# A change to a kernel

A Trainium2 kernel in raw Bass. Each change is traced through the code before it is run; then its result is given, and at the end why.

## The inputs

From the reference program:

~~~python
kernel_name = 'mk_gnn_resnorm_d2_gnn_r8_43d098'
~~~

The reference program's inputs, by name, type and shape:

~~~text
x: float32 [6250, 128]
src: int32 [100000]
dst: int32 [100000]
edge_attr_64: float32 [100000, 64]
edge_weight: float32 [100000]
L0_gnn_Wm: float32 [257, 128]
L0_gnn_bm: float32 [128]
L0_gnn_W1: float32 [256, 128]
L0_gnn_b1: float32 [128]
L0_gnn_W2: float32 [128, 128]
L0_gnn_b2: float32 [128]
L1_gnn_node_att_W: float32 [3, 128, 128]
L1_gnn_rel_att_W: float32 [3, 128, 128]
L1_gnn_rel_att_W1: float32 [3, 64, 128]
L1_gnn_rel_att_b1: float32 [3, 128]
L1_gnn_rel_att_W2: float32 [3, 128]
L1_gnn_rel_att_b2: float32 [3]
L1_gnn_node_fc_W: float32 [128, 128]
L1_gnn_node_fc_b: float32 [128]
L1_gnn_edge_fc_W: float32 [64, 64]
L1_gnn_edge_fc_b: float32 [64]
L1_gnn_out_fc_W: float32 [256, 128]
L1_gnn_out_fc_b: float32 [128]
L1_gnn_gate_W: float32 [128, 1]
L1_gnn_gate_b: float32 [1]
~~~

## The kernel

This version passes the check below. Parts that the changes do not touch are left out, as marked.

~~~python
from contextlib import ExitStack
import concourse.bass as bass
from concourse import mybir
F32 = mybir.dt.float32
I32 = mybir.dt.int32
BF16 = mybir.dt.bfloat16
F32R = mybir.dt.float32r
ALU = mybir.AluOpType
ACT = mybir.ActivationFunctionType
X = mybir.AxisListType.X
P = 128
N, E, D, DE, M = 6250, 100000, 128, 64, 3
# ... lines 13 to 17 left out
GJ = 4
NG = 8
# ... lines 20 to 28 left out
ROOT = float(2.0 ** 50)
PAD_DST = 8191
SRC, DST, ST, FIRST, START = 0, P, 2 * P, 3 * P, 3 * P + 1
TW = 3 * P + 8
EP = 784
EC = EP * P
PG = EP // GJ
G4 = GJ * P
EPS = 1e-5
MINIT = -(-(NT - TAIL * GJ) // IJ)
MAXIT = -(-(NT + -(-N // W) - TAIL * GJ) // IJ)
assert MAXIT * IJ + TAIL * GJ <= JP and NBLK == CB * NCH and NT < PAD_DST
GATE_BANKS = (7, 0, 1, 2, 3, 4)
class Count:
    def __init__(self, eng, sem, base=0):
        self.eng, self.sem, self.base, self.n = eng, sem, base, 0
    def add(self, ins):
        self.n += 1
        ins.then_inc(self.sem, 1)
        return self.n
    def wait(self, n=None):
        self.eng.wait_ge(self.sem, self.base + (self.n if n is None else n))
    def link(self, ins):
        self.add(ins)
        self.wait()
class Semaphores:
    def __init__(self, nc):
        self.nc, self.open, self.ended = nc, [], []
    def __call__(self, *names):
        got = [self.nc.alloc_semaphore(n) for n in names]
        self.open += got
        return got
    def kept(self, *names):
        return [self.nc.alloc_semaphore(n) for n in names]
    def clear_ended(self):
        for s in self.ended:
            self.nc.gpsimd.sem_clear(s)
    def phase_over(self):
        for s in self.ended:
            self.nc.release_semaphore(s)
        self.open, self.ended = [], self.open
def tensors(nc, ctx):
    def sb(name, shape, dt=F32):
        return ctx.enter_context(nc.sbuf_tensor(name, shape, dt))
    t = {}
    t["shift_ident"] = sb("shift_ident", [P, 1 + P])
    t["ident"], t["shift"] = t["shift_ident"][:, 1:1 + P], t["shift_ident"][:, 0:P]
    t["one"] = sb("one", [P, 1])
    t["iota_w"] = sb("iota_w", [P, W])
    t["nit"] = sb("nit", [P, 2], I32)
    t["src_col"] = sb("src_col", [P, JP], I32)
    t["rel_col"] = sb("rel_col", [P, JP])
    t["iota_r"] = sb("iota_r", [P, P])
    t["iota_c"] = sb("iota_c", [P, NBLK])
    t["end_idx"] = sb("end_idx", [P, NBLK], I32)
    t["tile_of_job"] = sb("tile_of_job", [P, JC], I32)
    t["hT"] = sb("hT", [P, ACCW])
    t["has_n"] = sb("has_n", [P, NBLK])
    t["gate_n"] = sb("gate_n", [P, NBLK])
    t["acc"] = sb("acc", [P, 5, ACCW])
    t["gate_col"] = sb("gate_col", [P, M, JP])
    late = Carve(t["src_col"][:, :].bitcast(F32))
    t["wout"], t["outb"], t["gb"] = late((1 + M) * P), late(P), late(1)
    t["banks"] = ctx.enter_context(nc.psum_tensor("banks", [P, 8, 512], F32))
    t["psum"] = [t["banks"][:, i, :] for i in range(8)]
# ... lines 94 to 99 stand in the diff
    def __call__(self, cols, dt=F32, parts=P):
        words = cols if dt in (F32, I32) else -(-cols // 2)
        ap = self.region[0:parts, self.at:self.at + words]
        self.at += words
        assert self.at <= self.region.shape[1], self.at
        return ap if dt == F32 else ap.bitcast(dt)
class RunsInput:
    def __init__(self, nc, ctx, new_sems, t):
        (self.edges_loaded, self.weights_loaded, self.x_loaded, self.out_weights_loaded, self.tables_stored) = new_sems.kept(
            "b_edges_loaded", "b_weights_loaded", "b_x_loaded", "b_out_weights_loaded", "b_tables_stored")
        self.gathered = new_sems.kept(*[f"b_gathered{s}" for s in range(RG)])
        self.ca = ca = region(nc, ctx, "b_region", 8190)
        self.cb = cb = Carve(t["acc"][:, 2:5, :].rearrange("p a b -> p (a b)"))
        self.H = cb(HB * ST16 * P).rearrange("p (k f) -> p k f", f=P)
        self.rows = cb(RG * G4).rearrange("p (s j f) -> p s j f", s=RG, j=GJ)
        self.idx, self.wgt, self.rst = ca(EP, I32), ca(EP), ca(EP)
        self.sideI = ca(4, I32)
        self.weT, self.w1, self.be = ca(2 * DE, parts=DE), ca(M * P, parts=DE), ca(1, parts=DE)
        self.b1, self.w2 = ca(M), ca(M)
        self.wwb = ca(P)
        self.wd, self.w1a, self.w1b, self.w2n = ca(P), ca(P), ca(P), ca(P)
        self.bm, self.hb1 = ca(1), ca(1)
        self.b2r = ca(P)
        ow = Carve(t["gate_col"][:, :, :].rearrange("p a b -> p (a b)"))
        self.att, self.rel = ow(M * P), ow(M * P)
        self.o1, self.o2, self.wout = ow(P), ow(P), ow((1 + M) * P)
    def load_edges(self, sp, i):
        by_part = lambda ap, off: ap[off:off + EC].rearrange("(p k) -> p k", p=P)
        for to, src in ((self.idx, by_part(i["src"], 0)), (self.rst.bitcast(I32), by_part(i["dst"], 1)),
                        (self.sideI[:, 0:2], by_part(i["dst"], 0)[:, 0:2]),
                        (self.sideI[:, 2:4], by_part(i["dst"], 1 + EP)[:, 0:2]), (self.wgt, by_part(i["w"], 0))):
            sp.dma_start(to, src).then_inc(self.edges_loaded, 16)
    def load_feature_weights(self, sp, i):
        for to, src in ((self.wwb, i["ww"].partition_broadcast(P)), (self.weT[:, 0:DE], i["weT"]),
                        (self.weT[:, DE:2 * DE], i["weT"]),
                        (self.w1.rearrange("d (m f) -> d m f", m=M), i["w1"].rearrange("m d f -> d m f")),
                        (self.be, i["be"]), (self.hb1, i["b1"]), (self.b1, i["b1T"]), (self.w2, i["w2T"])):
            sp.dma_start(to, src).then_inc(self.weights_loaded, 16)
    def load_out_weights(self, sp, i):
        for to, src in ((self.att.rearrange("p (m f) -> p m f", m=M), i["attT"].rearrange("m j d -> j m d")),
                        (self.rel.rearrange("p (m f) -> p m f", m=M), i["relT"].rearrange("m j d -> j m d")),
                        (self.o1, i["outW"][0:D, :]), (self.o2, i["outW"][D:2 * D, :])):
            sp.dma_start(to, src).then_inc(self.out_weights_loaded, 16)
    def load_node_weights(self, sp, i):
        for to, src in ((self.wd, i["Wm"][0:D, :]), (self.w1a, i["W1"][0:D, :]), (self.w1b, i["W1"][D:2 * D, :]),
                        (self.w2n, i["W2"]), (self.bm, i["bm"]), (self.b2r, i["b2v"].partition_broadcast(P))):
            sp.dma_start(to, src).then_inc(self.x_loaded, 16)
    def gather(self, pool, d, g, j):
        s, k = g % RG, g * GJ + j
        pool.indirect_dma_start(self.rows[:, s, j, :], None, d["B"],
                                bass.IndirectOffsetOnAxis(self.idx[:, k:k + 1], 0)).then_inc(self.gathered[s], 16)
def phase_tables(nc, new_sems, t, i, d, runs):
    with ExitStack() as ctx:
        (ld, ldw, cst, ch, stt, peS, peR, peT, cpT, pb, bcp) = new_sems("a_loaded", "a_ws_loaded", "a_consts", "a_chain", "a_tiles_stored",
            "a_prefix_done", "a_rows_done", "a_transposed", "a_transposed_copied", "a_b_product", "a_b_copied")
        jr, = new_sems.kept("a_jobs_gathered")
        flat = runs.tables_stored
        ldx = new_sems(*[f"a_x_loaded{c}" for c in range(NCH)])
        bst = new_sems("a_b_even_stored", "a_b_odd_stored")
        accf = t["acc"][:, :, :].rearrange("p a b -> p (a b)")
        ca = cb = Carve(accf)
        v3 = lambda ap, a: ap.rearrange("p (a b) -> p a b", a=a)
        dI = v3(ca(TC * P, I32), TC)
        prevI = v3(ca(TC * P, I32), TC)
        srcI = v3(ca(TC * P, I32), TC)
# ... lines 165 to 182 left out
        bank = t["psum"]
        ident, ones = t["ident"], ca(P)
        block = ctx.enter_context(nc.Block())
        @block.gpsimd
        def _(pool):
# ... lines 188 to 192 left out
            c.add(nc.gpsimd.affine_select(out=ident[:, :], in_=ident[:, :], compare_op=ALU.not_equal, fill=1.0,
                                          base=0, pattern=[[-1, P]], channel_multiplier=1))
            c.add(nc.gpsimd.affine_select(out=upper, in_=ones, compare_op=ALU.is_gt, fill=0.0,
# ... lines 196 to 306 left out
        def _(pe):
# ... lines 308 to 323 left out
            for k in range(TC):
                last = nc.tensor.matmul(bank[2 + k // 4][:, k % 4 * P:k % 4 * P + P],
                                        rec[:, k, START:START + 1].to_broadcast([P, P]), ident[:, :],
# ... lines 327 to 331 left out
            nc.tensor.matmul(bank[0][0:JC, 0:P], base, ident[:, :], start=True, stop=True).then_inc(peT, 1)
            pe.wait_ge(ch, CH_BASE)
            for n, field in enumerate((job[:, :, SRC:SRC + P], rel)):
                for half in range(2):
                    if n:
                        pe.wait_ge(cpT, 2 * n - 1 + half)
                    for k in range(4):
                        last = nc.tensor.matmul(bank[2 + half][:, k * P:(k + 1) * P], field[:, half * 4 + k, :],
                                                ident[:, :], start=True, stop=True)
# ... lines 341 to 346 left out
                    act.wait_ge(bst[c % 2], 16 * (c // 2))
                k = 4 + c % 2 * 2
                nc.scalar.activation(bo[c % 2][:, 0:4 * P], bank[k][:, :], ACT.Copy)
                nc.scalar.activation(bo[c % 2][:, 4 * P:CN], bank[k + 1][:, 0:CN - 4 * P], ACT.Copy).then_inc(bcp, 1)
CH_KM = 12
CH_REC = CH_KM + 3 + 1
CH_TJ = CH_REC + 3 + 2 + JC + 1
CH_BASE = CH_TJ + 8 + 1
def group_bases(nc, ring, eng_type, q, count=GJ):
    at = q % NG * GJ
    _, v = nc.values_load_multi_w_load_instructions(
        ring[0:1, at:at + count], engines=[eng_type], min_val=0, max_val=N,
        skip_runtime_bounds_check_because="the table's entries are held to at most N when it is made")
    return v
def iterations(eng, t):
    return eng.value_load(t["nit"][0:1, 0:1], min_val=MINIT, max_val=MAXIT)
def iterations_but_one(eng, t):
    return eng.value_load(t["nit"][0:1, 1:2], min_val=MINIT - 1, max_val=MAXIT - 1)
def gather_rows(nc, pool, t, table, idx, rows, idx_ready, rows_used, rows_turned, weights_turned, gathered, after_first,
                products_done, scored, spread):
    rest = iterations_but_one(pool, t)
    def gathers(q, part=range(GJ)):
        hold(pool)
        for j in part:
            s = q * GJ + j
            pool.indirect_dma_start(rows[:, s, :], None, table,
                                    bass.IndirectOffsetOnAxis(idx[:, s:s + 1], 0)).then_inc(gathered[q], 16)
    pool.wait_ge(idx_ready, NG)
    for q in range(NG):
        if q in PRODUCTS_BY:
            pool.wait_ge(products_done, PRODUCTS_BY[q])
        if q in TURNED_BY:
            pool.wait_ge(rows_turned, TURNED_BY[q] + NG)
        gathers(q)
        if q == 0:
            after_first()
    with pool.Fori(0, rest) as it:
        for q in range(NG):
            pool.wait_ge(rows_turned, it * NG + (NG + q - LAG + 1 + NG))
            pool.wait_ge(idx_ready, it * NG + (NG + q + 1))
            pool.wait_ge(rows_used, it * NG + (NG + q + 1))
            gathers(q, range(0, GJ // 2))
            pool.wait_ge(weights_turned, it * NG + (NG + q - LAGW + 1 + NG))
            gathers(q, range(GJ // 2, GJ))
    for q in range(TAIL):
        pool.wait_ge(idx_ready, rest * NG + (NG + q + 1))
        pool.wait_ge(rows_used, rest * NG + (NG + q + 1))
        gathers(q)
RG = 6
LAG = 3
PRODUCTS_BY = {2: 4, 3: 8, 4: 13}
TURNED_BY = {5: 1, 6: 2, 7: 3}
LAGW = 6
ST16 = 16
LASTST = 4
AHEAD = 3
HB = 3
LEASH = 4
LOOKS_FROM = 12
NE = 8
NEC = -(-PG // NE)
UNITS = PG // 2
UC = NE // 2
assert PG == 2 * UNITS and NE == 2 * UC
MARK_AT, SEL_AT, COUNT_AT, STEP = 2, 0, 7, 2
# ... lines 412 to 417 stand in the diff
def phase_runs(nc, new_sems, t, i, d, runs):
    with ExitStack() as ctx:
        (pre, pre2, ch, ex, flg, hse, tm, ra, dt, gc, ohd, sel, cnt, has, fxi, fxd, enT, enc, enb,
         hr, hrc, gd, h1, h1c, h2, h2d, xbd, owp, owc, ows) = new_sems(*["b_" + n for n in (
                "fold_product", "fold_copied", "chain", "extra_chain", "flag_rows",
                "setup_done", "mlp_product", "relu_done", "dots_done", "gates_copied", "owner_marked",
                "owner_rows", "owner_counted", "counts_shifted", "fix_index", "fix_done",
                "end_turned", "end_scanned", "end_turned_back", "has_rows", "has_copied", "part_done", "hidden",
                "hidden_copied", "hidden_out", "hidden_out_taken", "x_biased", "out_product", "out_copied",
                "out_stored")])
        fg, fsc = new_sems.kept("b_fix_gathered", "b_fix_stored")
        ld, wld, xl, owl, gat = (runs.edges_loaded, runs.weights_loaded, runs.x_loaded, runs.out_weights_loaded, runs.gathered)
        hst = new_sems(*[f"b_runs_stored{s}" for s in range(HB)])
        eld = new_sems("b_even_features_loaded", "b_odd_features_loaded")
        gst = new_sems(*[f"b_gates_stored{s}" for s in range(2)])
        ca, cb, rows, H = runs.ca, runs.cb, runs.rows, runs.H
        other = Carve(t["gate_col"][:, :, :].rearrange("p a b -> p (a b)"))
        rt = [[c(2 * G4) for _ in range(M)] for c in (cb, other)]
        wgt, rst, dF = runs.wgt, runs.rst, ca(EP + 1)
        dI = rst.bitcast(I32)
        ea = cb(2 * UC * G4).rearrange("p (s e) -> p s e", s=2 * UC)
        gout = [cb(G4) for _ in range(2)]
        wf, w2m = ca(M * P), ca(M * (W + 1))
        weT, w1, be, b1, w2, wwb, sideI = runs.weT, runs.w1, runs.be, runs.b1, runs.w2, runs.wwb, runs.sideI
        bf = ca(M)
        side = ca(4)
        mine = ca(NBLK), ca(NBLK)
        later = ca(P)
        oh = [ca(P) for _ in range(2)]
        scr = ca(EP)
        cp = ca(2 * NBLK).rearrange("p (a b) -> p a b", a=2)
        cross, pen, single, fix = ca(1), ca(1), ca(1), ca(1)
        fixI = ca(1, I32)
        penrow, crossrow = ca(P), ca(P)
        total, prev = ca(NBLK), ca(NBLK)
        ctot, inn, fixrows, fixed = ca(P), ca(P), ca(P), ca(P)
        wd, w1a, w1b, w2n, bm, hb1, b2r = runs.wd, runs.w1a, runs.w1b, runs.w2n, runs.bm, runs.hb1, runs.b2r
        nhb1 = ca(1)
        hrep, G = cb(G4), cb(G4)
        att, rel, o1, o2, wout = runs.att, runs.rel, runs.o1, runs.o2, runs.wout
        xT = t["hT"]
        negH1 = t["acc"][:, 0, :]
        xb = t["acc"][:, 1, 0:NP].rearrange("p (b f) -> p b f", f=P)
        bank, banks = t["psum"], t["banks"]
        ident = t["ident"]
        two = lambda k, a, z: banks[:, k:k + 2, a:z]
        halves = lambda ap: ap.rearrange("p (h e) -> p h e", h=2)
        block = ctx.enter_context(nc.Block())
        LASTR = 2 * EP
        def all_stored(s):
            n = len(range(s, EP // ST16, HB))
            return 16 * (n + LASTST - 1 if (EP // ST16 - 1) % HB == s else n)
        def r_done(k):
            return 2 * k + 3 if k < EP - 1 else LASTR
        @block.gpsimd
        def _(pool):
            for g in range(AHEAD, PG):
                if g >= RG:
                    pool.wait_ge(ch, r_done(4 * (g - RG) + 3))
                u = g // 2
                for j in range(GJ):
                    if u > LEASH and (g % 2, j) == (0, 0):
                        pool.wait_ge(dt, u - 3 if u >= LOOKS_FROM else u - LEASH)
                    if u >= LOOKS_FROM and (g % 2, j) == (0, 2):
                        pool.wait_ge(tm, M * u - 5)
                    if u >= LOOKS_FROM and (g % 2, j) == (1, 1):
                        pool.wait_ge(tm, M * u - 3)
                    if u >= LOOKS_FROM and (g % 2, j) == (1, 3):
                        pool.wait_ge(dt, u - 2)
                    runs.gather(pool, d, g, j)
            new_sems.clear_ended()
            pool.wait_ge(fxi, 1)
            for s in range(HB):
                pool.wait_ge(hst[s], all_stored(s))
            pool.indirect_dma_start(fixrows, None, d["runs"],
                                    bass.IndirectOffsetOnAxis(fixI[:, 0:1], 0)).then_inc(fg, 16)
            pool.wait_ge(fxd, 1)
            pool.indirect_dma_start(d["runs"], bass.IndirectOffsetOnAxis(fixI[:, 0:1], 0), fixed, None
                                    ).then_inc(fsc, 16)
            pool.wait_ge(fsc, 16)
        @block.sync
        def _(sp):
            sp.wait_ge(owc, 1)
            sp.dma_start(d["wout"], wout).then_inc(ows, 16)
            for b in range(EP // ST16):
                s = b % HB
                steps = ST16 if b < EP // ST16 - 1 else ST16 // LASTST
                for a in range(0, ST16, steps):
                    sp.wait_ge(ch, r_done(ST16 * b + a + steps - 1))
                    sp.dma_start(d["runs"][0:EC, :].rearrange("(p k) f -> p k f", p=P)
                                 [:, ST16 * b + a:ST16 * b + a + steps, :],
                                 H[:, s * ST16 + a:s * ST16 + a + steps, :]).then_inc(hst[s], 16)
                if b == 1:
                    sp.wait_ge(runs.tables_stored, (1 + 1 + 1 + GJ + 1) * 16)
                    sp.dma_start(xb.rearrange("p b f -> p (b f)"), i["xrow"]).then_inc(xl, 16)
            for s in range(HB):
                sp.wait_ge(hst[s], all_stored(s))
            sp.wait_ge(xl, 7 * 16)
        @block.tensor
        def _(pe):
            pe.wait_ge(wld, 8 * 16)
            nc.tensor.matmul(bank[0][:, 0:M * P], weT, w1, start=True, stop=True)
            for m in range(M):
                last = nc.tensor.matmul(bank[1][:, m:m + 1], w1[:, m * P:(m + 1) * P], be, start=True, stop=True)
            last.then_inc(pre, 1)
            pe.wait_ge(flg, 1)
            nc.tensor.matmul(bank[2][:, 0:P], cross.to_broadcast([P, P]), ident[:, :], start=True, stop=True)
            nc.tensor.matmul(bank[2][:, P:2 * P], pen.to_broadcast([P, P]), ident[:, :], start=True, stop=True
                             ).then_inc(pre, 1)
            pe.wait_ge(owl, 4 * 16)
            for k in range(M):
                nc.tensor.matmul(bank[3][:, 0:P], att[:, k * P:(k + 1) * P], o1, start=(k == 0), stop=(k == M - 1))
            for m in range(M):
                last = nc.tensor.matmul(bank[3][:, (1 + m) * P:(2 + m) * P], rel[:, m * P:(m + 1) * P], o2,
                                        start=True, stop=True)
# ... lines 533 to 542 stand in the diff
                        last = nc.tensor.matmul(bank[4 + n % 2 * 2 + h][:, :],
                                                wf[h * DE:(h + 1) * DE, m * P:(m + 1) * P],
# ... lines 545 to 550 stand in the diff
                for h in range(2):
                    for m in range(M):
                        col = m * (W + 1) + 1 - h
                        last = nc.tensor.matmul(bank[3][m * W:(m + 1) * W, :], w2m[:, col:col + W],
                                                rt[u % 2][m][:, h * G4:(h + 1) * G4], start=(h == 0), stop=(h == 1))
                last.then_inc(dt, 1)
            def owner_rows(b):
                pe.wait_ge(ohd, b + 1)
                if b:
                    pe.wait_ge(cnt, b)
                nc.tensor.matmul(bank[1][:, 0:EP // 2], oh[b % 2], dF[:, 0:EP // 2], start=True, stop=True)
                nc.tensor.matmul(bank[2][:, 0:EP // 2 + 1], oh[b % 2], dF[:, EP // 2:EP + 1], start=True, stop=True
                                 ).then_inc(sel, 1)
            def hidden_out(c):
                z, n = widths(c)
                pe.wait_ge(h1c, c + 1)
                for k in range(z):
                    last = nc.tensor.matmul(bank[0][:, k * P:(k + 1) * P], negH1[:, c * G4 + k * P:c * G4 + (k + 1) * P],
                                            w2n, start=True, stop=True)
                last.then_inc(h2, 1)
            def shifted_counts():
                pe.wait_ge(cnt, NBLK)
                view = bank[0][:, 0:2 * NBLK].rearrange("p (a b) -> p a b", a=2)
                nc.tensor.matmul(view, t["shift"], cp, start=True, stop=True)
                nc.tensor.matmul(bank[0][0:1, 2 * NBLK:4 * NBLK], ident[:, P - 1:P], cp, start=True, stop=True
                                 ).then_inc(has, 1)
            def node_part(c):
                z, n = widths(c)
                if c == 0:
                    pe.wait_ge(xl, 7 * 16)
                    pe.wait_ge(has, 2)
                else:
                    pe.wait_ge(h2d, c)
                    pe.wait_ge(gd, c)
                for k in range(z):
                    nc.tensor.matmul(bank[0][:, k * P:(k + 1) * P],
                                     t["has_n"][:, 4 * c + k:4 * c + k + 1].to_broadcast([P, P]), ident[:, :],
                                     start=True, stop=True)
                nc.tensor.matmul(bank[1][:, 0:n], wd, xT[:, c * G4:c * G4 + n], start=True, stop=True).then_inc(hr, 1)
            def hidden_part(c):
                z, n = widths(c)
                pe.wait_ge(gd, c + 1)
                if c:
                    pe.wait_ge(h1c, c)
                nc.tensor.matmul(bank[2][:, 0:n], w1a, xT[:, c * G4:c * G4 + n], start=True, stop=False)
# ... lines 596 to 601 stand in the diff
                    dots(g // 2)
                b, off = divmod(g - SEL_AT, STEP)
                if 0 <= b < NBLK and off == 0:
                    owner_rows(b)
                if g == SHIFT_AT:
                    shifted_counts()
                c, off = divmod(g - PART_PE, PART_STEP)
                if 0 <= c < NC4 and off == 0:
                    node_part(c)
                if 0 <= c < NC4 and off == 2:
                    hidden_part(c)
                if 0 <= c < NC4 and off == 4:
                    hidden_out(c)
            pe.wait_ge(ch, LASTR)
            nc.tensor.transpose(bank[0][:, 0:P], H[:, (EP - 1) % (HB * ST16), :], ident[:, :]).then_inc(enT, 1)
            pe.wait_ge(enc, 1)
            nc.tensor.transpose(bank[1][:, 0:P], inn, ident[:, :]).then_inc(enb, 1)
        @block.scalar
        def _(act):
            def load(k):
                s = k % 2
                act.dma_start(ea[:, s * UC:(s + 1) * UC, :].rearrange("p s e -> p (s e)"), i["ea8"][k, :, :]
                              ).then_inc(eld[s], 16)
            load(0)
            load(1)
            act.wait_ge(pre2, 1)
            def relus(u):
                for m in range(M):
                    n = M * u + m
                    act.wait_ge(tm, n + 1)
                    if m == 0 and u >= 2:
                        act.wait_ge(dt, u - 1)
                    nc.scalar.activation(rt[u % 2][m].rearrange("p (h e) -> p h e", h=2),
                                         two(4 + n % 2 * 2, 0, G4), ACT.Relu, bias=bf[:, m:m + 1]).then_inc(ra, 1)
            def store(u):
                act.wait_ge(gc, u + 1)
                to = d["gates"][2 * u * GJ:2 * (u + 1) * GJ, :].rearrange("(h t) (m e) -> h m t e", h=2, m=M)
                for h in range(2):
                    act.dma_start(to[h], gout[u % 2][h:h + (M - 1) * W + 1:W, :].rearrange("m (t e) -> m t e", t=GJ)
                                  ).then_inc(gst[u % 2], 16)
            act.wait_ge(owp, 1)
            nc.scalar.activation(wout, bank[3][:, :], ACT.Copy, scale=1.0 / 3.0).then_inc(owc, 1)
            relus(0)
            act.wait_ge(ows, 16)
            for g in range(PG):
                u = g // 2
                if g % 2 == 0:
                    if u + 1 < UNITS:
                        relus(u + 1)
                    act.wait_ge(dt, u + 1)
                    if u >= 2:
                        act.wait_ge(gst[u % 2], 32 * (u // 2))
                    nc.scalar.activation(gout[u % 2][0:M * W, :], bank[3][0:M * W, :], ACT.Copy).then_inc(gc, 1)
                    k, at = divmod(u + 1, UC)
                    if at == UC - 1 and k + 2 < NEC:
                        load(k + 2)
                    if u:
                        store(u - 1)
                c, off = divmod(g - PART_PE, PART_STEP)
                if 0 <= c < NC4 and off == 0:
                    z, n = widths(c)
                    act.wait_ge(hr, c + 1)
                    if c:
                        act.wait_ge(gd, c)
                    nc.scalar.activation(hrep[:, 0:n], bank[0][:, 0:n], ACT.Copy).then_inc(hrc, 1)
# ... lines 667 to 675 left out
        def _(dve):
# ... lines 677 to 709 left out
            def extra(g):
# ... lines 711 to 718 left out
                k, off = divmod(g - PART_DVE, PART_STEP)
# ... lines 720 to 778 left out
            def less_hidden(k):
# ... lines 780 to 783 left out
                nc.vector.tensor_tensor(v, v, blocks_view(bank[0], 0, z), ALU.subtract).then_inc(h2d, 1)
# ... lines 785 to 802 left out
def phase_nodes0(nc, new_sems, t, i, d):
    with ExitStack() as ctx:
# ... lines 805 to 829 left out
        bank, banks = t["psum"], t["banks"]
        OUT = [bank[3], bank[7]]
        H = banks[:, 5:7, 0:2 * (P + 1)].rearrange("p a (b f) -> p a b f", f=P + 1)
        ident = t["ident"]
# ... lines 834 to 870 left out
        def _(pe):
            pe.wait_ge(wld, 5 * 16)
            def turn_rows(c):
# ... lines 874 to 877 left out
                for k in range(z):
                    last = nc.tensor.transpose(bank[c % 2][:, k * P:(k + 1) * P], ends[:, 4 * c + k, :], ident[:, :])
# ... lines 880 to 895 left out
            def turn_x1(c):
# ... lines 897 to 900 left out
                for k in range(z):
                    last = nc.tensor.transpose(bank[4][:, k * P:(k + 1) * P], x1[c % 2][:, k, :], ident[:, :])
# ... lines 903 to 912 left out
            def turn_gates(*which):
                for s, b in enumerate(GATE_BANKS):
                    if b in which:
                        for k in range(4):
                            nc.tensor.transpose(bank[b][:, k * P:(k + 1) * P], jg[:, s % 2 * 4 + k, s // 2, :], ident[:, :])
# ... lines 918 to 970 left out
        def _(dve):
# ... lines 972 to 1004 left out
            def copy_h_rows(c):
# ... lines 1006 to 1009 left out
                to = hrow[c % 2].rearrange("p (a b f) -> p a b f", a=2, f=P)
                gate = t["gate_n"][:, 4 * c:4 * c + z]
                if z == 4:
                    nc.vector.tensor_copy(gate.rearrange("p (a b) -> p a b", a=2), H[:, :, :, P])
                    last = nc.vector.tensor_tensor(to, H[:, :, :, 0:P],
                                                   fcbr.unsqueeze(1).unsqueeze(1).to_broadcast([P, 2, 2, P]), ALU.add)
                else:
                    nc.vector.tensor_copy(gate, H[:, 0, 0:z, P])
                    last = nc.vector.tensor_tensor(to[:, 0, 0:z, :], H[:, 0, 0:z, 0:P],
# ... lines 1019 to 1033 left out
def phase_edges(nc, new_sems, t, i, d):
    with ExitStack() as ctx:
        (zero, idxr, tp, hc, wn, sT, pn, mn, sl, lkp, vv, rf, ex, fa, pt, wt, bw, ohs, res, pwl, owl, rpd, hcp, hcc, gsd, ug, ad, sc, ch) = new_sems(
# ... lines 1037 to 1065 left out
        bank, banks = t["psum"], t["banks"]
        TURNED, SCORES, WEIGHTS, BOUNDS = bank[0], bank[1], bank[2], bank[3]
        ident, one = t["ident"], t["one"]
# ... lines 1069 to 1074 left out
        CREDIT = NG
        LEAD = 4
        half = NG // 2
        assert TAIL == half
        def over_groups(eng, body):
            for q in range(-LEAD, 0):
                body(0, q, NG)
            last = iterations_but_one(eng, t)
            with eng.Fori(0, last) as it:
                for q in range(NG):
                    body(it, q, NG + NG)
            for q in range(NG + TAIL):
                body(last, q, NG + TAIL)
        def lap(q):
            return q // NG + 1
        @block.gpsimd
        def _(pool):
            def credit():
                for n, (s, per) in enumerate([(hc, 1), (tp, 1), (wn, 1), (sT, 1), (pn, 1), (mn, 1), (sl, 1), (vv, 1),
                                              (rf, 1), (ex, 1), (fa, 1), (pt, 1), (wt, 1), (bw, 1), (ug, 1), (ad, GJ)]):
                    nc.gpsimd.memset(start[:, n:n + 1], 0.0).then_inc(s, per * CREDIT)
            gather_rows(nc, pool, t, d["h"], idx, rows, idxr, ug, tp, pt, gat, credit, hcp, sT, vv)
            new_sems.clear_ended()
        @block.sync
        def _(sp):
            sp.dma_start(gb2, i["b2"].partition_broadcast(P)).then_inc(pwl, 16)
            sp.dma_start(fc, i["fc"]).then_inc(pwl, 16)
            sp.dma_start(fcb, i["fcb"]).then_inc(pwl, 16)
            sp.dma_start(links[:, 0:2 * JP], d["link"].partition_broadcast(P)).then_inc(lk, 16)
            nit = iterations(sp, t)
            def load_rel(it, h):
                sp.wait_ge(rf, it * NG + (half * (h + 1) - NG + CREDIT))
                hold(sp)
                sp.dma_start(relr[:, half * h:half * (h + 1), :].rearrange("p s e -> p (s e)"),
                             d["rel"][:, bass.ds(it * (NG * P) + half * h * P, half * P)].unsqueeze(1)
                             .to_broadcast([GJ, W, half * P])).then_inc(rl[h], 16)
            def load_bases(it, k):
                sp.wait_ge(ad, it * (NG * GJ) + (2 * (k + 1) - NG + CREDIT) * GJ)
                hold(sp)
                sp.dma_start(bases[0:1, 2 * k * GJ:2 * (k + 1) * GJ],
                             d["base"].rearrange("(a n) -> a n", a=1)[:, bass.ds(it * IJ + 2 * k * GJ, 2 * GJ)]
                             ).then_inc(bl[k], 16)
            with sp.Fori(0, nit) as it:
                for h in range(2):
                    load_rel(it, h)
                    load_bases(it, 2 * h)
                    load_bases(it, 2 * h + 1)
            load_rel(nit, 0)
            load_bases(nit, 0)
            load_bases(nit, 1)
            sp.wait_ge(rl[0], nit * 16 + 16)
            sp.wait_ge(rl[1], nit * 16)
            for k in range(NG // 2):
                sp.wait_ge(bl[k], nit * 16 + (16 if k < TAIL // 2 else 0))
            sp.wait_ge(idxr, nit * NG + TAIL)
            hold(sp)
            sp.dma_start(t["wout"], d["wout"]).then_inc(owl, 16)
            sp.dma_start(t["outb"], i["outb"].partition_broadcast(P)).then_inc(owl, 16)
            sp.dma_start(t["gb"], i["gb"].partition_broadcast(P)).then_inc(owl, 16)
            sp.wait_ge(owl, 3 * 16)
        @block.tensor
        def _(pe):
            pe.wait_ge(pwl, 3 * 16)
            for c in range(NC4):
                z, n = widths(c)
                if c >= 2:
                    pe.wait_ge(hcc, c - 1)
                nc.tensor.matmul(bank[5 + c % 2][:, 0:n], fc, t["hT"][:, c * G4:c * G4 + n], start=True, stop=True
                                 ).then_inc(hcp, 1)
            pe.wait_ge(hcc, NC4)
            pe.wait_ge(gsd, 2 * M)
            def turn_rows(it, q):
                s = q % NG
                pe.wait_ge(gat[s], it * 64 + 64 * lap(q))
                pe.wait_ge(hc, it * NG + (q - 1 + 1 + CREDIT))
                for j in range(GJ):
                    last = nc.tensor.transpose(TURNED[:, j * P:(j + 1) * P], rows[:, s * GJ + j, :], ident[:, :])
                last.then_inc(tp, 1)
            def scores(it, q):
                pe.wait_ge(hc, it * NG + (q + 1 + CREDIT))
                pe.wait_ge(wn, it * NG + (q + 1 + CREDIT))
                pe.wait_ge(mn, it * NG + (q - 1 + 1 + CREDIT))
                for j in range(GJ):
                    last = nc.tensor.matmul(SCORES[j * W:(j + 1) * W, 0:P], win[q % 2][:, j * W:(j + 1) * W],
                                            hs[q % 2][:, j * P:(j + 1) * P], start=True, stop=True)
                last.then_inc(sT, 1)
            def spread(it, q):
                pe.wait_ge(mn, it * NG + (q + 1 + CREDIT))
                pe.wait_ge(sl, it * NG + (q + 1 + CREDIT))
                pe.wait_ge(rf, it * NG + (q - 1 + 1 + CREDIT))
                nc.tensor.matmul(BOUNDS[:, 0:8], vals[q % 2][:, 8:9].to_broadcast([P, P]), sel[q % 2][:, 0:8],
                                 start=True, stop=True).then_inc(vv, 1)
            def turn_weights(it, q):
                pe.wait_ge(ex, it * NG + (q + 1 + CREDIT))
                pe.wait_ge(wt, it * NG + (q - 1 + 1 + CREDIT))
                nc.tensor.transpose(WEIGHTS[:, 0:P], PT[q % 2], ident[:, :]).then_inc(pt, 1)
            def sums(it, q):
                s = q % NG
                pe.wait_ge(wt, it * NG + (q + 1 + CREDIT))
                pe.wait_ge(bw, it * NG + (q + 1 + CREDIT))
                pe.wait_ge(ad, it * (NG * GJ) + (q - 2 + 1 + CREDIT) * GJ)
                for j in range(GJ):
                    nc.tensor.matmul(U[q % 2][:, :, j, :], rows[:, s * GJ + j, :], wts[q % 2][:, j, :, :],
                                     start=True, stop=True)
                for k in range(1 + M):
# ... lines 1180 to 1195 stand in the diff
        def _(act):
            act.wait_ge(pwl, 3 * 16)
            for s, b in enumerate(GATE_BANKS):
                m, half = s // 2, s % 2
                nc.scalar.activation(t["gate_col"][:, m, half * 512:half * 512 + 512], bank[b][:, :], ACT.Sigmoid,
                                     bias=gb2[:, m:m + 1]).then_inc(gsd, 1)
            for c in range(NC4):
                z, n = widths(c)
                act.wait_ge(hcp, c + 1)
                nc.scalar.activation(t["hT"][:, c * G4:c * G4 + n], bank[5 + c % 2][:, 0:n], ACT.Identity, bias=fcb
                                     ).then_inc(hcc, 1)
            act.wait_ge(gsd, 2 * M)
            act.wait_ge(hcc, NC4)
            nc.scalar.activation(t["gate_col"][:, :, :], t["gate_col"][:, :, :], ACT.Exp).then_inc(gsd, 1)
            act.wait_ge(lk, 16)
            act.wait_ge(zero, 2)
            def copy_rows(it, q):
                act.wait_ge(tp, it * NG + (q + 1 + CREDIT))
                act.wait_ge(sT, it * NG + (q - 2 + 1 + CREDIT))
                nc.scalar.activation(hs[q % 2], TURNED, ACT.Copy, scale=-1.0).then_inc(hc, 1)
            def windows(it, q):
                act.wait_ge(bl[q % NG // 2], it * 16 + 16 * lap(q))
                hold(act)
                base = group_bases(nc, bases, mybir.EngineType.Activation, q)
                act.wait_ge(sT, it * NG + (q - 2 + 1 + CREDIT))
                hold(act)
                for j in range(GJ):
                    last = nc.scalar.activation(win[q % 2][:, j * W:(j + 1) * W], t["hT"][:, bass.ds(base[j], W)],
                                                ACT.Copy)
                last.then_inc(wn, 1)
            def link_values(it, q):
                act.wait_ge(rf, it * NG + (q - 2 + 1 + CREDIT))
                act.wait_ge(fa, it * NG + (q - 2 + 1 + CREDIT))
                nc.scalar.activation(lnk[q % 2], links[:, bass.ds(it * (NG * 8) + q * 8, 9)], ACT.Copy
                                     ).then_inc(lkp, 1)
            def rescale(it, q):
                act.wait_ge(bl[q % NG // 2], it * 16 + 16 * lap(q))
                hold(act)
                base = group_bases(nc, bases, mybir.EngineType.Activation, q, 1)
                act.wait_ge(fa, it * NG + (q + 1 + CREDIT))
                act.wait_ge(ad, it * (NG * GJ) + (q + CREDIT) * GJ)
                w = acc[0:W, 4, bass.ds(base[0], 1)]
                nc.scalar.activation(w, w, ACT.Copy, scale=fac[q % 4][0:W, :]).then_inc(res, 1)
                w = acc[:, 0, bass.ds(base[0], 1)]
                nc.scalar.activation(w, w, ACT.Copy, scale=fac[q % 4]).then_inc(res, 1)
            def penalty(it, q):
                s = q % NG
                act.wait_ge(rl[s // (NG // 2)], it * 16 + 16 * lap(q))
                act.wait_ge(mn, it * NG + (q - 2 + 1 + CREDIT))
                nc.scalar.activation(pen[q % 2], relr[:, s, :], ACT.Square, bias=wneg, scale=ROOT).then_inc(pn, 1)
            def copy_weights(it, q):
                act.wait_ge(pt, it * NG + (q + 1 + CREDIT))
                act.wait_ge(ug, it * NG + (q - 2 + 1 + CREDIT))
                nc.scalar.activation(wts[q % 2][:, :, 0, :], WEIGHTS[:, 0:P].rearrange("p (j w) -> p j w", j=GJ),
                                     ACT.Copy).then_inc(wt, 1)
            def weigh(it, q):
                act.wait_ge(rf, it * NG + (q + 1 + CREDIT))
                act.wait_ge(pt, it * NG + (q - 2 + 1 + CREDIT))
                nc.scalar.activation(PT[q % 2], low[q % 2], ACT.Exp, bias=ref[q % 2], scale=-1.0).then_inc(ex, 1)
                act.wait_ge(lkp, it * NG + (q + 1))
                nc.scalar.activation(rp[q % 2], lnk[q % 2][:, 0:1], ACT.Identity, bias=vals[(q - 1) % 2][:, 7:8]
                                     ).then_inc(rpd, 1)
                act.wait_ge(rpd, it * NG + (q + 1))
                nc.scalar.activation(fac[q % 4], rp[q % 2], ACT.Exp, bias=vals[q % 2][:, 0:1], scale=-1.0
# ... lines 1260 to 1275 left out
        def _(dve):
# ... lines 1277 to 1296 left out
            def lowest(it, q):
# ... lines 1298 to 1301 left out
                dve.wait_ge(rf, it * NG + (q - 2 + 1 + CREDIT))
                hold(dve)
                nc.vector.tensor_tensor_reduce(low[q % 2], pen[q % 2], SCORES[:, 0:P], 1.0, BIG * 0.5,
                                               ALU.add, ALU.min, vals[q % 2][:, 8:9]).then_inc(mn, 1)
# ... lines 1306 to 1322 left out
            def references(it, q):
# ... lines 1324 to 1327 left out
                dve.wait_ge(rf, it * NG + (q - 1 + 1 + CREDIT))
                dve.wait_ge(lkp, it * NG + (q + 1))
                cc.add(nc.vector.tensor_scalar(selpen[a], sel[a], -BIG, BIG, ALU.mult, ALU.add))
                cc.link(nc.vector.tensor_tensor_scan(fwd, lnk[a][:, 0:8], BOUNDS[:, 0:8], vals[b][:, 7:8],
# ... lines 1332 to 1335 left out
                nc.vector.tensor_tensor_reduce(selpen[a], vals[a], selpen[a], 1.0, BIG * 0.5, ALU.add, ALU.min,
                                               ref[a]).then_inc(rf, 1)
            two_bases = []
            def add_windows(it, q):
# ... lines 1340 to 1347 left out
                for j in range(GJ):
                    if j:
                        dve.wait_ge(ad, at + j)
                    w = acc[:, :, bass.ds(base[j], W)]
                    nc.vector.tensor_tensor(w, w, UZ[q % 2][:, :, j, :], ALU.add).then_inc(ad, 1)
# ... lines 1353 to 1372 left out
def phase_nodes1(nc, new_sems, t, i, d, out):
    with ExitStack() as ctx:
# ... lines 1375 to 1394 left out
        bank = t["psum"]
        ident = t["ident"]
# ... lines 1397 to 1442 left out
        def _(pe):
# ... lines 1444 to 1455 left out
            def turn_sums(to, a, z):
                for b in range(a, z):
                    last = nc.tensor.matmul(to[:, K * b:K * (b + 1)], acc[:, 4, b * P:(b + 1) * P], ident[:, 0:P:W],
# ... lines 1459 to 1520 left out
        def _(dve):
# ... lines 1522 to 1538 left out
            def join(c):
                z, n = widths(c)
                dve.wait_ge(bi, c + 1)
                for k in range(1, K):
                    to, before = sA[c % 2], done if k > 1 else None
                    done = []
                    for b in range(z):
                        if before:
                            h_.wait(before[b])
                        last = nc.vector.scalar_tensor_tensor(to[:, b, :], bank_of(c, b, k), rz[:, 4 * c + b, k:k + 1],
                                                              to[:, b, :], ALU.mult, ALU.add)
# ... lines 1550 to 1634 left out
~~~

## The check

Each version is built for the chip and then run in the instruction-level simulator with its race detector on. The run must end, and the outputs must be finite and agree with the reference within bounds. A version can fail by a data race, a semaphore race, a deadlock, NaN or inf, wrong values, a read of memory that it has not written, or a refusal by the build. The simulator fills memory that was never written with NaN and refuses most reads of bytes that still belong to an earlier tile.

## Change 1, to the kernel above

~~~diff
--- before.py
+++ after.py
@@ -94,6 +94,10 @@
     return t
 def region(nc, ctx, name, words):
     return Carve(ctx.enter_context(nc.sbuf_tensor(name, [P, words], F32))[:, :])
+def idle_products(nc, t, to, n):
+    halves = t["ident"].bitcast(BF16)
+    for _ in range(n):
+        nc.tensor.matmul(to, halves[:, 0:P], halves[:, 0:2 * P], start=True, stop=True)
 class Carve:
     def __init__(self, region):
         self.region, self.at = region, 0
@@ -412,6 +416,8 @@
 SHIFT_AT, HAS_AT = 100, 105
 PART_PE, PART_DVE, PART_STEP = 104, 108, 5
 NC4 = -(-NBLK // 4)
+PARTS_END = PART_DVE + PART_STEP * (NC4 - 1) + 6
+IDLE_RUNS, IDLE_EDGES = 4, 2
 def widths(c):
     z = min(4, NBLK - 4 * c)
     return z, z * P
@@ -533,10 +539,15 @@
             last.then_inc(owp, 1)
             pe.wait_ge(pre2, 1)
             pe.wait_ge(owc, 1)
+            def fill(u):
+                if 2 * u < SHIFT_AT - 2 or 2 * u > PARTS_END + 4:
+                    idle_products(nc, t, bank[0][:, 0:2 * P], IDLE_RUNS)
             def mlp(u):
                 pe.wait_ge(eld[u // UC % 2], 16 * (u // UC // 2 + 1))
                 for m in range(M):
                     n = M * u + m
+                    if m == 2:
+                        fill(u)
                     if n >= 2:
                         pe.wait_ge(ra, n - 1)
                     for h in range(2):
@@ -545,6 +556,7 @@
                                                 ea[h * DE:(h + 1) * DE, u % (2 * UC), :], start=True, stop=True)
                     last.then_inc(tm, 1)
             def dots(u):
+                fill(u)
                 pe.wait_ge(ra, 3 * (u + 1))
                 if u:
                     pe.wait_ge(gc, u)
@@ -596,6 +608,8 @@
                 nc.tensor.matmul(bank[2][:, 0:n], w1b, G[:, 0:n], start=False, stop=True).then_inc(h1, 1)
             mlp(0)
             for g in range(PG):
+                if g == PARTS_END:
+                    pe.wait_ge(h2d, NC4)
                 if g % 2 == 0:
                     if g // 2 + 1 < UNITS:
                         mlp(g // 2 + 1)
@@ -1180,16 +1194,23 @@
                     last = nc.tensor.matmul(Z[q % 2][k * W:(k + 1) * W, :], one[:, 0:1].to_broadcast([P, W]),
                                             wts[q % 2][:, :, k, :], start=True, stop=True)
                 last.then_inc(ug, 1)
+            def fill():
+                idle_products(nc, t, BOUNDS[:, P:3 * P], IDLE_EDGES)
             def group(it, q, end):
                 if q + 4 < end:
+                    fill()
                     turn_rows(it, q + 4)
                 if 0 <= q + 3 < end:
+                    fill()
                     scores(it, q + 3)
                 if 0 <= q + 2 < end:
+                    fill()
                     spread(it, q + 2)
                 if 0 <= q + 1 < end:
+                    fill()
                     turn_weights(it, q + 1)
                 if q >= 0:
+                    fill()
                     sums(it, q)
             over_groups(pe, group)
         @block.scalar
~~~

### Trace

1. The diff, hunk by hunk.
- Hunk 1 adds `idle_products`: n matmuls, both operands `t["ident"].bitcast(BF16)`, output `to`, `start=True, stop=True`, no increment and no wait.
- Hunk 2 adds `PARTS_END`, `IDLE_RUNS = 4`, `IDLE_EDGES = 2`.
- Hunk 3 adds `fill(u)` in `phase_runs`, which writes `bank[0][:, 0:256]`, and calls it in `mlp` before m = 2.
- Hunk 4 calls `fill(u)` at the head of `dots(u)`.
- Hunk 5 adds `pe.wait_ge(h2d, NC4)` at `g == PARTS_END`.
- Hunk 6 adds `fill()` in `phase_edges`, which writes `BOUNDS[:, 128:384]` (bank 3), before each of the five TensorE steps of `group`.

2. Operands of `idle_products`. `ident` is 128 fp32 columns of `shift_ident`, offset one word; viewed as bf16 it is [128, 256] and starts on a 4-byte boundary. The stationary is [128, 128], the moving [128, 256], the output 256 fp32 columns, inside one bank. SBUF bf16 in and fp32 PSUM out are legal for TensorE. The halves of 1.0f are 0x0000 and 0x3F80, so the products are finite. `ident` is written by `affine_select` in `phase_tables`, before the existing reads of it on TensorE. No space is added.

3. Constants. N = 6250 gives 49 blocks of 128; the line that sets NBLK is left out, but `PRODUCTS_BY = {…, 4: 13}` waits on `hcp`, which counts to NC4, and agrees with NC4 = 13. So PARTS_END = 108 + 5·12 + 6 = 174. PG = 196, UNITS = 98. `fill(u)` fires for 2u < 98 (u ≤ 48) and for 2u > 178 (u ≥ 90).

4. Early fills in bank 0, question one: is the prologue's use of bank 0 finished? The prologue writes `bank[0][:, 0:M * P]` and increments `pre`. The first fill is in `mlp(0)`, after `pe.wait_ge(pre2, 1)`. `pre2` is named "fold_copied" and ScalarE also waits on it before it uses `bf`. The VectorE lines that increment it are left out; the printed wait stands between the fold and the fill.

5. Early fills, question two: do they reach the window in which bank 0 holds data? `mlp(48)` is issued at g = 94 and `dots(48)` at g = 96. `shifted_counts` writes bank 0 at g = 100 with `start=True`. The Trainium skill's page "PSUM — Partial Sum Buffer" states that matmuls start and complete in program order, and all these use the same row tile. The last early fill therefore lands before `shifted_counts`, and no other printed line reads bank 0 for g < 100.

6. Late fills in bank 0. The last `node_part(12)` is at g = 164, `hidden_out(12)` at g = 168. The first late fill is `mlp(90)`, issued at g = 178, after the new wait at g = 174. Readers of bank 0 on the printed lines of `phase_runs`: ScalarE's `hrep` copy (after `hr`), and VectorE's `less_hidden`, which increments `h2d`. `h2d` ≥ 13 covers the last `less_hidden`. The `hrep` copy for c = 12 is covered through `pe.wait_ge(gd, c + 1)` in `hidden_part` at g = 166, given that `gd` follows the use of `hrep`; that VectorE line is left out. The final `transpose(bank[0][:, 0:P], …)` comes after the last fill on the same queue. Bank 0 is closed on the printed lines.

7. Can the new wait hang? `h2d` must reach 13 while TensorE stands at g = 174. VectorE starts part 12 at its g = 108 + 60 = 168, and the constant's +6 places the end by g = 174. TensorE has by then issued `hidden_out(12)`, `mlp(87)` and `dots(86)`. GpSimd's gather for g = 174 or 175 (u = 87) needs `dt` ≥ 84 or 85, `tm` ≥ 256 or 258; TensorE has produced `dt` = 87 and `tm` = 264. The gathers flow. Where VectorE calls `less_hidden` is left out; the printed waits show no cycle.

8. Hunk 6: who else uses bank 3 in the loop? TensorE's `spread` writes `BOUNDS[:, 0:8]` on all 128 partitions and increments `vv`. VectorE's `references` reads it: `tensor_tensor_scan(fwd, lnk[a][:, 0:8], BOUNDS[:, 0:8], …)`, and its closing `tensor_tensor_reduce` increments `rf`. In the passing code the only TensorE write to bank 3 in this loop is guarded by `pe.wait_ge(rf, it * NG + (q - 1 + 1 + CREDIT))`, so `spread(q)` follows `references(q-1)`.

9. Run `group` by hand with CREDIT = 8, it = 0. At q = −2: fill, `turn_rows(2)`, fill, `scores(1)`, fill, `spread(0)`; `vv` rises to 9. VectorE may now scan `BOUNDS[:, 0:8]` for group 0, which ends with `rf` = 9. At q = −1 TensorE issues `fill()` at once, two matmuls into bank 3 columns 128 to 383, all four quadrants, with no wait in front of them. The last wait on `rf` passed was `rf` ≥ 8, met by the credit. The next, `rf` ≥ 9, stands inside `spread(1)`, after three more fills. The waits in between are `gat`, `hc` for `turn_rows(3)`, `hc`, `wn`, `mn` for `scores(2)` and `mn`, `sl` for `spread(1)`; the first fill precedes them all.

10. A middle trip, q = 3: `spread(5)` raises `vv` to 14, then `fill()` follows directly, before the waits of `turn_weights(4)` (`ex` ≥ 13, which implies only `rf` ≥ 13, group 4). `references(5)` reads bank 3 at that moment. The same holds on every later trip that issues `spread`. Nothing orders the TensorE write to bank 3 against the VectorE read of bank 3. The columns are disjoint, but the same PSUM page states that two engines on one bank and quadrant collide whether or not they touch the same bytes, and that guarding must go by bank.

11. An earlier use of bank 3 in this phase: `GATE_BANKS` holds 3, read by ScalarE's Sigmoid loop, each incrementing `gsd`. `pe.wait_ge(gsd, 2 * M)` precedes `over_groups`, so the first fill at q = −4 comes after all six reads. Is the data in columns 0 to 7 harmed by the fills? `start=True` clears written-bits over the bank, not data, and `spread` itself always starts a new group, so values would stand apart from the collision.

12. Weighing. Bank 0 in `phase_runs` is fenced by `pre2`, program order and the new `h2d` wait; the hang of step 7 is not supported by any printed line. The fault that follows from printed lines is the one of steps 9 and 10: an unguarded TensorE write into bank 3 beside VectorE's scan of `BOUNDS[:, 0:8]`, unordered on every schedule from the first group on. The forecast is a data race in the form of a PSUM bank conflict in `phase_edges`.

Verdict before the run: it fails with a data race (chance of passing: 10 in 100).

### Result

The version failed with a data race.

~~~text
PsumBankConflict: PSUM bank conflict (core 0): DVE READ(banks) and the earlier PE WRITE(banks) both use PSUM bank 3, partitions 0-31, and nothing orders them: the earlier instruction is PE instruction #2252 and engine DVE is only synchronized with PE instructions through #2238.
Prior Instruction I-12316 :  PE Matmult out=[dt.float32@banks_set+1664:[[4096, 128], [1, 256]]] in=[dt.bfloat16@shift_ident_set+2:[[258, 128], [1, 256]], dt.bfloat16@shift_ident_set+2:[[258, 128], [1, 128]]] start_tensor_calc=True stop_tensor_calc=True tile_size=(128, 128) tile_position=(0, 0) 
Current Instruction I-14957 : DVE TensorScalarPtr out=[dt.float32@d_region_set+9481:[[9588, 128], [1, 8]]] in=[dt.float32@d_region_set+9463:[[9588, 128], [1, 8]], dt.float32@d_region_set+9461:[[9588, 128], [1, 1]], dt.float32@banks_set+1536:[[4096, 128], [1, 8]]] op0=AluOpType.add reverse0=False op1=AluOpType.min reverse1=False apply_transpose=False is_tensor_scalar_addr=False is_scalar_tensor_tensor=True is_tensor_tensor_scan=True negate_second_output=False  update:S[d_scan_chain]++1
~~~

## Trying a fix

Steps 9 and 10 found it: PE #2252, the fill at banks offset 1664, against the DVE scan of 1536, bank 3; DVE knows PE only through #2238. Each fill needs a bank already released: its own step's, after that step's waits, since no bank stands idle.

~~~diff
--- before.py
+++ after.py
@@ -1162,4 +1162,5 @@
                 pe.wait_ge(gat[s], it * 64 + 64 * lap(q))
                 pe.wait_ge(hc, it * NG + (q - 1 + 1 + CREDIT))
+                fill(TURNED[:, 0:2 * P])
                 for j in range(GJ):
                     last = nc.tensor.transpose(TURNED[:, j * P:(j + 1) * P], rows[:, s * GJ + j, :], ident[:, :])
@@ -1169,4 +1170,5 @@
                 pe.wait_ge(wn, it * NG + (q + 1 + CREDIT))
                 pe.wait_ge(mn, it * NG + (q - 1 + 1 + CREDIT))
+                fill(SCORES[:, 0:2 * P])
                 for j in range(GJ):
                     last = nc.tensor.matmul(SCORES[j * W:(j + 1) * W, 0:P], win[q % 2][:, j * W:(j + 1) * W],
@@ -1177,4 +1179,5 @@
                 pe.wait_ge(sl, it * NG + (q + 1 + CREDIT))
                 pe.wait_ge(rf, it * NG + (q - 1 + 1 + CREDIT))
+                fill(BOUNDS[:, P:3 * P])
                 nc.tensor.matmul(BOUNDS[:, 0:8], vals[q % 2][:, 8:9].to_broadcast([P, P]), sel[q % 2][:, 0:8],
                                  start=True, stop=True).then_inc(vv, 1)
@@ -1182,4 +1185,5 @@
                 pe.wait_ge(ex, it * NG + (q + 1 + CREDIT))
                 pe.wait_ge(wt, it * NG + (q - 1 + 1 + CREDIT))
+                fill(WEIGHTS[:, 0:2 * P])
                 nc.tensor.transpose(WEIGHTS[:, 0:P], PT[q % 2], ident[:, :]).then_inc(pt, 1)
             def sums(it, q):
@@ -1188,4 +1192,8 @@
                 pe.wait_ge(bw, it * NG + (q + 1 + CREDIT))
                 pe.wait_ge(ad, it * (NG * GJ) + (q - 2 + 1 + CREDIT) * GJ)
+                halves = ident.bitcast(BF16)[:, 0:P]
+                for j in range(2 * IDLE_EDGES):
+                    nc.tensor.matmul(U[q % 2][:, :, j, :], halves, halves.rearrange("p (k w) -> p k w", k=1 + M),
+                                     start=True, stop=True)
                 for j in range(GJ):
                     nc.tensor.matmul(U[q % 2][:, :, j, :], rows[:, s * GJ + j, :], wts[q % 2][:, j, :, :],
@@ -1195,21 +1203,16 @@
                                             wts[q % 2][:, :, k, :], start=True, stop=True)
                 last.then_inc(ug, 1)
-            def fill():
-                idle_products(nc, t, BOUNDS[:, P:3 * P], IDLE_EDGES)
+            def fill(to):
+                idle_products(nc, t, to, IDLE_EDGES)
             def group(it, q, end):
                 if q + 4 < end:
-                    fill()
                     turn_rows(it, q + 4)
                 if 0 <= q + 3 < end:
-                    fill()
                     scores(it, q + 3)
                 if 0 <= q + 2 < end:
-                    fill()
                     spread(it, q + 2)
                 if 0 <= q + 1 < end:
-                    fill()
                     turn_weights(it, q + 1)
                 if q >= 0:
-                    fill()
                     sums(it, q)
             over_groups(pe, group)
~~~

Every fill now follows the waits that already protect the step's own writes to that bank, and the step overwrites what its readers use. No wait or increment is added, so no new cycle arises. The risks are the layout of U, whose defining line is left out, the overlap of a full-width fill with the narrower column tiles of scores, and a second conflict that the first one hid in left-out code. They weigh little. Chance of passing: 85 in 100.

The patched version passed the check.

The pass confirms in the simulator, not on a chip, that the fills into bank 3 ahead of the wait on `rf` were the fault; the patch still fills the same columns, behind that wait. It cures it: each full trip has twelve products, eight of 256 columns and four of 128 in place of ten of 256, but they now follow all their step's waits, so TensorE no longer fills those waits, which gives up part of the change. "No bank stands idle" and the reshaping for `U` guess at left-out lines. The bank 0 hunks were not tested alone.

## Why change 1 failed

The rule comes from the Trainium skill's page "PSUM — Partial Sum Buffer": two engines on one bank and quadrant collide even at disjoint columns. Before the change the one printed loop write to bank 3 in `phase_edges` was the matmul of `spread`, held behind its wait on `rf`.

By that page a chip raises `PSUM_COLLISION` and the colliding read mostly returns wrong data when the accesses overlap in time (not run).

The trace in hindsight. Steps 8 to 10 decided it, and they hold: they found the filler after `spread` with no `rf` wait in between. Steps 3, 4, 6 and 7 rested on left-out lines (NBLK, the increments of `pre2` and `gd`, the calls of `less_hidden`). The patched version keeps the bank 0 fills and the `h2d` wait unchanged, and its pass settles those doubts for the simulator only. The message does not say which trip's filler was caught.

To carry over. When filler matmuls are added, list every other engine that reads or writes the target PSUM bank in the quadrants that the filler writes, unused columns or not. Where there is one, each filler must be ordered after that engine's earlier accesses and before its later ones: here, after the wait that releases the bank and before the increment that hands it to the reader.
